# Ordering of the partition-sum, scores and route-transpose uses of the shared PSUM bank in the fused top-k mask and MoE kernel

A Trainium2 kernel in raw Bass, reviewed for correctness before it was run.

## The reference

~~~python
import numpy as np
import jax
import jax.numpy as jnp
def _softmax(x, axis=-1):
    return jax.nn.softmax(x, axis=axis)
def _gelu(x):
    return jax.nn.gelu(x, approximate=True)
def _silu(x):
    return jax.nn.silu(x)
def _sigmoid(x):
    return jax.nn.sigmoid(x)
def _layernorm(x, axis=-1, eps=1e-05):
    m = jnp.mean(x, axis=axis, keepdims=True)
    v = jnp.var(x, axis=axis, keepdims=True)
    return (x - m) / jnp.sqrt(v + eps)
def _scatter_add(tgt, idx, src, axis=0):
    return tgt.at[idx].add(src)
def _segment_sum(src, seg, n):
    return jax.ops.segment_sum(src, seg, n)
kernel_name = 'mk_adaln_ffn_d1_seqx_r2_c25687'
def setup_inputs(seed: int=0):
    np.random.seed(seed)
    _w = jnp.asarray
    def _rec_inputs():
        import jax
        import jax.numpy as jnp
        _rk = jax.random.key(seed)
        x = 8.748e-05 + 1 * jax.random.normal(jax.random.fold_in(_rk, 1), (4, 1024, 1024), jnp.float32)
        _lenS = 1024 - jax.random.randint(jax.random.fold_in(_rk, 7), (4,), 0, max(1, 1024 // 4) + 1, jnp.int32)
        _lenS2 = 1024 - jax.random.randint(jax.random.fold_in(_rk, 8), (4,), 0, max(1, 1024 // 4) + 1, jnp.int32)
        fside_BxSx1_0 = -0.00499425 + 1.0058 * jax.random.normal(jax.random.fold_in(_rk, 11), (4, 1024, 1), jnp.float32)
        cond_2048 = 0.00513981 + 1.0024 * jax.random.normal(jax.random.fold_in(_rk, 12), (4, 1024), jnp.float32)
        return (x, fside_BxSx1_0, cond_2048)
    x, fside_BxSx1_0, cond_2048 = _rec_inputs()
    def _L0_cond_setup():
        import jax, jax.numpy as jnp
        import numpy as np
        G, N, K = (16, 1024, 10240)
        key = jax.random.key(seed)
        k1, k2, k3 = jax.random.split(key, 3)
        return {'emb_s': jax.random.normal(k1, (G, N, 1), dtype=jnp.float32), 'emb_t': jax.random.normal(k2, (G, 1, N), dtype=jnp.float32), 'attention_weights': jax.random.normal(k3, (G, N, N), dtype=jnp.float32), 'k': K}
    _L0_cond_all = _L0_cond_setup()
    _L0_cond_in = {k: v for k, v in _L0_cond_all.items() if k in ()}
    del _L0_cond_all
    def _L0_ffn_setup():
        import jax, jax.numpy as jnp
        import numpy as np
        B, S, H = (4, 1024, 1024)
        E = 8
        F = H // E
        TOPK = 2
        LORA_R = 16
        LORA_SCALE = 1.0
        key = jax.random.key(seed)
        ks = jax.random.split(key, 7)
        x = jax.random.normal(ks[0], (B, S, H), dtype=jnp.float32)
        G = jax.random.normal(ks[1], (H, E), dtype=jnp.float32)
        gate_w = jax.random.normal(ks[2], (E, F, H), dtype=jnp.float32) * np.float32(np.sqrt(2.0 / H))
        up_w = jax.random.normal(ks[3], (E, F, H), dtype=jnp.float32) * np.float32(np.sqrt(2.0 / H))
        down_w = jax.random.normal(ks[4], (E, H, F), dtype=jnp.float32) * np.float32(np.sqrt(2.0 / F))
        lora_A = jax.random.normal(ks[5], (E, LORA_R, H), dtype=jnp.float32) * np.float32(np.sqrt(2.0 / H))
        lora_B = jax.random.normal(ks[6], (E, H, LORA_R), dtype=jnp.float32) * np.float32(np.sqrt(2.0 / LORA_R))
        return {'x': x, 'G': G, 'gate_w': gate_w, 'up_w': up_w, 'down_w': down_w, 'lora_A': lora_A, 'lora_B': lora_B}
    _L0_ffn_all = _L0_ffn_setup()
    _L0_ffn_in = {k: v for k, v in _L0_ffn_all.items() if k in ('G', 'gate_w', 'up_w', 'down_w', 'lora_A', 'lora_B')}
    del _L0_ffn_all
    return {'x': x, 'fside_BxSx1_0': fside_BxSx1_0, 'cond_2048': cond_2048, 'L0_ffn_G': _L0_ffn_in['G'], 'L0_ffn_gate_w': _L0_ffn_in['gate_w'], 'L0_ffn_up_w': _L0_ffn_in['up_w'], 'L0_ffn_down_w': _L0_ffn_in['down_w'], 'L0_ffn_lora_A': _L0_ffn_in['lora_A'], 'L0_ffn_lora_B': _L0_ffn_in['lora_B']}
def reference(x, fside_BxSx1_0, cond_2048, L0_ffn_G, L0_ffn_gate_w, L0_ffn_up_w, L0_ffn_down_w, L0_ffn_lora_A, L0_ffn_lora_B):
    import jax
    import jax.numpy as jnp
    def _L0_cond_ref(emb_s, emb_t, attention_weights, k):
        import jax, jax.numpy as jnp
        import numpy as np
        G, N, K = (16, 1024, 10240)
        g, n = (emb_s.shape[0], emb_s.shape[1])
        adj = emb_s * emb_t
        att = jax.nn.softmax(attention_weights, axis=-1) * (1.0 / np.sqrt(n).astype(np.float32))
        adj = adj * att
        diag = jnp.arange(n)
        adj = adj.at[:, diag, diag].set(-jnp.inf)
        flat = adj.reshape(g, n * n)
        _, idx = jax.lax.top_k(flat, k)
        rows = jnp.arange(g)[:, None]
        out = jnp.zeros((g, n * n), dtype=adj.dtype).at[rows, idx].set(1.0)
        return out.reshape(g, n, n)
    def _L0_ffn_ref(x, G, gate_w, up_w, down_w, lora_A, lora_B):
        import jax, jax.numpy as jnp
        import numpy as np
        B, S, H = (4, 1024, 1024)
        E = 8
        F = H // E
        TOPK = 2
        LORA_R = 16
        LORA_SCALE = 1.0
        scores = jax.nn.softmax(jnp.einsum('bsh,he->bse', x, G), axis=-1)
        value, indices = jax.lax.top_k(scores, TOPK)
        onehot = jax.nn.one_hot(indices, E, dtype=value.dtype)
        w = jnp.einsum('bsk,bske->bse', value, onehot)
        gate = jax.nn.silu(jnp.einsum('bsh,efh->bsef', x, gate_w))
        up = jnp.einsum('bsh,efh->bsef', x, up_w)
        gated = gate * up
        out = jnp.einsum('bsef,bse,ehf->bsh', gated, w, down_w)
        lr = jnp.einsum('bsh,erh->bser', x, lora_A)
        out = out + LORA_SCALE * jnp.einsum('bser,bse,ehr->bsh', lr, w, lora_B)
        return out
    x = x + _L0_ffn_ref(_L0_cond_ref(fside_BxSx1_0, cond_2048[:, None, :], x, 10240), L0_ffn_G, L0_ffn_gate_w, L0_ffn_up_w, L0_ffn_down_w, L0_ffn_lora_A, L0_ffn_lora_B)
    return x
_drawn_inputs = setup_inputs
def setup_inputs(seed=0):
    import zlib
    import numpy as np
    out = dict(_drawn_inputs(seed))
    spreads = {}
    factors = {'L0_ffn_gate_w': 2.778, 'L0_ffn_up_w': 2.766, 'L0_ffn_down_w': 2.764}
    for name, (base, spread) in spreads.items():
        noise = np.random.default_rng([zlib.crc32(name.encode()), seed]).standard_normal(out[name].shape)
        drawn = base * np.exp(spread * noise) if base else spread * noise
        out[name] = jnp.asarray(drawn.astype(out[name].dtype))
    for name, factor in factors.items():
        out[name] = (out[name] * factor).astype(out[name].dtype)
    return out
~~~

## The kernel before

This version failed with a data race:

~~~text
PsumBankConflict: PSUM bank conflict (core 0): DVE READ(pm) and the earlier PE WRITE(pm) both use PSUM bank 7, partitions 0-31, and nothing orders them: the earlier instruction is PE instruction #490 and engine DVE is only synchronized with PE instructions through #489. Two engines may not access one 2048-byte PSUM bank within the same 32-partition quadrant at the same time, reads included and whether or not their bytes overlap (here partitions 0-127 on PE and 0-127 on DVE): the bank is one single-ported RAM per partition and the hardware does not arbitrate. On trn2 the NEFF runs to completion and NRT reports TRAINIUM_NC_ERROR_TYPE_PSUM_COLLISION (NRT_EXEC_COMPLETED_WITH_ERR, code 1004), a colliding read can return corrupted data and a colliding Activation or DVE write is mostly dropped; measured for every pairing of a PE write, an Activation read or write and a DVE read or write in one block, clean across quadrants and across banks. Order the two with a semaphore wait, or put them on different banks. (neuron-cc's scheduler fences such pairs, in a pass concourse does not run; Tile serializes the accesses to each PSUM bank.)
Prior Instruction I-912 :  PE Matmult wait:S[dve_counted]>=R[PE_tmp_909] out=[dt.float32@pm_set+200:[[512, 128], [1, 1]]] in=[dt.float32@small_set+66:[[112, 128], [1, 1]], dt.float32@ones_set:[[128, 128], [1, 128]]] start_tensor_calc=True stop_tensor_calc=True tile_size=(128, 128) tile_position=(0, 0)  update:S[summed]++1
[cut]
~~~

~~~python
from contextlib import ExitStack
import concourse.bass as bass
from concourse import mybir
ALU = mybir.AluOpType
ACT = mybir.ActivationFunctionType
AX = mybir.AxisListType
F32 = mybir.dt.float32
F16 = mybir.dt.float16
BF16 = mybir.dt.bfloat16
I32 = mybir.dt.int32
U32 = mybir.dt.uint32
P = 128
K_TOP = 10240
SEARCH_STEPS = 10
DVE_COLS = 3072
GUESS = 7.17
SLOPE = 1.3 / 1.92
FLT_TINY = 2.0 ** -100
LOWEST = -3.4028234663852886e38
W_LIFT = 2.0 ** 14
TO_POWER = 2.0 ** 23 + 1.0
ROUTE_LIFT = 2.0 ** 12
def build(nc, x, side, cond, G, gate_w, up_w, down_w, lora_A, lora_B, out):
    B, S, H = x.shape
    E, F, _ = gate_w.shape
    R = lora_A.shape[1]
    C = S // P
    HT = H // P
    NJ = 2 * E + 1
    LORA = 2 * E
    NK = E + 1
    HALVES = 2
    TOK = S // HALVES
    CH = C // HALVES
    SLOTS = HALVES * NK
    N2 = H // TOK
    OUTS = C * N2
    PARTS = 3
    NV = C * S
    ACT_COLS = NV - DVE_COLS
    STEPS = SEARCH_STEPS
    ALONE = 5
    SUMS = STEPS + 2
    assert F == P and E * R == P and E == 8 and TOK == 512 and C == 8 and N2 == 2
    SLOT_SCALE = {1: (0, 1), 2: (2, 3), 3: (4, 5), 4: (6, 7)}
    SLOT_STEP = {5: 1, 6: 2, 7: 3, 8: 4}
    BANK_STEP = {0: 5, 1: 6, 2: 7, 3: 8, 4: 9, 5: 10}
    MASK_BANK, CHECK_BANK = 6, 7
    with ExitStack() as ctx:
        def sb(name, shape, dt):
            return ctx.enter_context(nc.sbuf_tensor(name, shape, dt))
        def ps(name, shape, dt=F32):
            return ctx.enter_context(nc.psum_tensor(name, shape, dt))
        def sem(name):
            return ctx.enter_context(nc.semaphore(name))
        w1_hi = sb("w1_hi", [P, HT, NJ, P], F16)
        w1_lo = sb("w1_lo", [P, HT, NJ, P], F16)
        g_parts = sb("g_parts", [P, HT, PARTS, E], BF16)
        wd = sb("wd", [P, NK, H], F32)
        maskT = sb("maskT", [P, HT, S], F16)
        mask = sb("mask", [P, NV], F16)
        v = sb("v", [P, C, S], F32)
        gated = sb("gated", [P, NK, TOK], F32)
        t_row = sb("t_row", [P, S], F32)
        stage = sb("stage", [P, 2, H], F32)
        act_out = sb("act_out", [P, 2, TOK], F32)
        ones = sb("ones", [P, P], F32)
        neg_half = sb("neg_half", [P, P], F32)
        ident = sb("ident", [P, P], F16)
        pick = sb("pick", [PARTS * E, NK, P], F16)
        wT = sb("wT", [PARTS * E, TOK], F16)
        w_parts = sb("w_parts", [P, C, PARTS, E], F16)
        small = sb("small", [P, 112], F32)
        v_flat = v[:, :, :].rearrange("p c s -> p (c s)")
        w_stage = maskT[:, :, :].rearrange("p a b -> p (a b)").bitcast(F32).rearrange(
            "p (n k) -> p n k", n=4)
        gated_flat = gated[:, :, :].rearrange("p a b -> p (a b)").bitcast(F16)
        half_hi = [gated_flat[:, i * H:(i + 1) * H] for i in range(2)]
        half_lo = [gated_flat[:, (2 + i) * H:(3 + i) * H] for i in range(2)]
        stage_flat = stage[:, :, :].rearrange("p a b -> p (a b)")
        ident32 = stage_flat[:, 0:P]
        g_raw = stage_flat[:, P:P + HT * E].rearrange("p (a e) -> p a e", a=HT)
        g_rest = stage_flat[:, 2 * P:2 * P + HT * E].rearrange("p (a e) -> p a e", a=HT)
        rt = act_out[:, :, :].rearrange("p a b -> p (a b)")
        def rt_part(i, dt=F32):
            return rt[:, i * C * E:(i + 1) * C * E].bitcast(dt).rearrange("p (c e) -> p c e", c=C)
        logits, top8, prob, onehot, rest = (rt_part(i) for i in (0, 1, 3, 4, 5))
        top_at = rt_part(2, U32)
        cells = [0]
        def cell(n=1):
            cells[0] += n
            assert cells[0] <= 112
            return small[:, cells[0] - n:cells[0]]
        descale = cell(NJ + 1)
        expert_no = cell(E)
        neg_max, row_sum, coef, side_t = cell(C), cell(C), cell(C), cell(C)
        z_route = cell(C)
        dve_cnt, act_cnt = cell(), cell()
        lo_pair, hi_pair, now_pair = cell(2), cell(2), cell(2)
        miss_pos, miss_neg = cell(2), cell(2)
        gap, width, t_sum, miss_all = cell(), cell(), cell(), cell()
        w_sum, w_c, w_d, w_scale = cell(2), cell(2), cell(2), cell(2)
        bit, code, cand, flip, keep = cell(), cell(), cell(), cell(), cell()
        part_cnt, all_cnt, eq_cnt, quota, carry, gt_all = (cell() for _ in range(6))
        neg_ones = cell()
        pg = ps("pg", [P, 2, TOK])
        pu = ps("pu", [P, 2, TOK])
        po = ps("po", [P, N2, TOK])
        pwb = ps("pwb", [P, TOK])
        pm = ps("pm", [P, TOK])
        scores = pm[:, 0:C * PARTS * E].rearrange("p (c k e) -> p c e k", c=C, k=PARTS)
        total = pm[:, 200:201]
        wT_ps = pm[0:PARTS * E, TOK // 2:TOK].bitcast(F16)
        turn_ps = pm[:, :].bitcast(F16).rearrange("p (t k) -> p t k", t=HT)
        w_banks = [b.bitcast(F16).rearrange("p (t k) -> p t k", t=HT)
                   for b in (pg[:, 0, :], pg[:, 1, :], pu[:, 0, :], pu[:, 1, :])]
        down_bank = po[:, :, :].rearrange("p a b -> p (a b)").rearrange("p (t k) -> p t k", t=HT)
        x_landed = [sem(f"x_landed{c}") for c in range(C)]
        t_landed, side_landed, g_landed = sem("t_landed"), sem("side_landed"), sem("g_landed")
        w_landed = [sem(f"w_landed{i}") for i in range(3)]
        consts_ready = sem("consts_ready")
        w_summed, w_scaled, hi_cut, w_cut = (sem(n) for n in ("w_summed", "w_scaled", "hi_cut", "w_cut"))
        w_turned, down_turned, w_stored = sem("w_turned"), sem("down_turned"), sem("w_stored")
        g_cut = sem("g_cut")
        max_ready, exp_done, v_scaled, diag_done = (
            sem(n) for n in ("max_ready", "exp_done", "v_scaled", "diag_done"))
        threshold_ready, dve_counted, act_counted, summed = (
            sem(n) for n in ("threshold_ready", "dve_counted", "act_counted", "summed"))
        mask_ready, mask_turned, maskT_ready = (sem(n) for n in ("mask_ready", "mask_turned", "maskT_ready"))
        scores_ready, logits_ready, probs_ready, route_ready, route_turned, route_stored = (
            sem(n) for n in ("scores_ready", "logits_ready", "probs_ready", "route_ready",
                             "route_turned", "route_stored"))
        gate_up_done, act_done, route_spread, gated_ready = (
            sem(n) for n in ("gate_up_done", "act_done", "route_spread", "gated_ready"))
        down_done, out_added = sem("down_done"), sem("out_added")
        residual_landed = [sem(f"residual_landed{i}") for i in range(2)]
        out_stored = [sem(f"out_stored{i}") for i in range(2)]
        x_rows = x.rearrange("b (p c) h -> b p c h", c=C)
        out_rows = out.rearrange("b (p c) h -> b p c h", c=C)
        side_rows = side.rearrange("b (p c) o -> b p (c o)", c=C)
        down_rows = down_w.rearrange("e (t p) f -> e p t f", p=P)
        lora_B_rows = lora_B.rearrange("e (t p) r -> p t e r", p=P)
        lora_A_rows = lora_A.rearrange("e r h -> (e r) h")
        def load_batch(q, n):
            q.dma_start(side_t, side_rows[n]).then_inc(side_landed, 16)
            q.dma_start(t_row[:, :], cond_rows(n)).then_inc(t_landed, 16)
            for c in range(C):
                q.dma_start(v[:, c, :], x_rows[n][:, c, :]).then_inc(x_landed[c], 16)
        def cond_rows(n):
            return cond[n].partition_broadcast(P)
        def act_counts(n, k):
            first = STEPS - ALONE
            if isinstance(n, int) and n == 0:
                return k - ALONE
            return first + STEPS * (n - 1) + k
        block = ctx.enter_context(nc.Block())
        @block.sync
        def _(sp):
            sp.dma_start(g_raw, G.rearrange("(t p) e -> p t e", p=P)).then_inc(g_landed, 16)
            def load_weights(e, lora):
                sp.wait_ge(w_cut, 2 * e)
                if lora:
                    sp.dma_start(w_stage[:, 0, :], lora_A_rows).then_inc(w_landed[0], 16)
                else:
                    sp.dma_start(w_stage[:, 0, :], gate_w[e]).then_inc(w_landed[0], 16)
                    sp.dma_start(w_stage[:, 1, :], up_w[e]).then_inc(w_landed[1], 16)
                sp.wait_ge(down_turned, e)
                tile = w_stage[:, 2, :]
                if lora:
                    for t in range(HT):
                        sp.dma_start(tile[:, t * P:(t + 1) * P].rearrange("p (e r) -> p e r", e=E),
                                     lora_B_rows[:, t]).then_inc(w_landed[2], 16)
                else:
                    sp.dma_start(tile.rearrange("p (t f) -> p t f", t=HT),
                                 down_rows[e]).then_inc(w_landed[2], 16)
            with sp.Fori(0, E) as e:
                load_weights(e, False)
            load_weights(E, True)
            sp.wait_ge(down_turned, NK)
            sp.wait_ge(g_cut, 1)
            def body(b):
                def load_residual(i):
                    sp.dma_start(stage[:, i % 2, :], x_rows[b][:, i, :]).then_inc(
                        residual_landed[i % 2], 16)
                for i in range(2):
                    sp.wait_ge(out_stored[i], 64 * b)
                    load_residual(i)
                for i in range(C):
                    sp.wait_ge(out_added, OUTS * b + N2 * (i + 1))
                    sp.dma_start(out_rows[b][:, i, :], stage[:, i % 2, :]).then_inc(
                        out_stored[i % 2], 16)
                    if i + 2 < C:
                        sp.wait_ge(out_stored[i % 2], 64 * b + 16 * (i // 2 + 1))
                        load_residual(i + 2)
            with sp.Fori(0, B) as b:
                body(b)
            for i in range(2):
                sp.wait_ge(out_stored[i], 64 * B)
        @block.gpsimd
        def _(pool):
            load_batch(pool, 0)
            nc.gpsimd.memset(ones[:, :], 1.0)
            nc.gpsimd.memset(neg_half[:, :], -0.5)
            nc.gpsimd.memset(ident[:, :], 0.0)
            nc.gpsimd.memset(neg_ones, -1.0)
            nc.gpsimd.memset(ident32, 0.0)
            nc.gpsimd.memset(pick[:, :, :], 0.0)
            nc.gpsimd.iota(expert_no.bitcast(I32), pattern=[[1, E]], base=0, channel_multiplier=0)
            pool.drain()
            for eye in (ident[:, :], ident32):
                nc.gpsimd.affine_select(out=eye, in_=eye, compare_op=ALU.not_equal, fill=1.0, base=0,
                                        pattern=[[-1, P]], channel_multiplier=1)
            for part in range(PARTS):
                eng = pick[:, 0:E, :]
                nc.gpsimd.affine_select(out=eng, in_=eng, compare_op=ALU.not_equal,
                                        fill=1.0 / ROUTE_LIFT, base=-part * E,
                                        pattern=[[-1, E], [0, P]], channel_multiplier=1)
                eng = pick[:, E, :].rearrange("p (e r) -> p e r", e=E)
                nc.gpsimd.affine_select(out=eng, in_=eng, compare_op=ALU.not_equal,
                                        fill=1.0 / ROUTE_LIFT, base=-part * E,
                                        pattern=[[-1, E], [0, R]], channel_multiplier=1)
                pool.drain()
            nc.gpsimd.tensor_copy(expert_no, expert_no.bitcast(I32))
            pool.drain()
            pool.sem_inc(consts_ready, 1)
            pool.wait_ge(g_landed, 16)
            rest_of = g_raw
            for part in range(PARTS):
                nc.gpsimd.tensor_copy(g_parts[:, :, part, :], rest_of)
                pool.drain()
                if part < PARTS - 1:
                    nc.gpsimd.tensor_tensor(g_rest, rest_of, g_parts[:, :, part, :], ALU.subtract)
                    pool.drain()
                    rest_of = g_rest
            pool.sem_inc(g_cut, 1)
            def diagonal(n):
                for c in range(C):
                    pool.wait_ge(v_scaled, C * n + c + 1)
                    nc.gpsimd.affine_select(out=v[:, c, :], in_=v[:, c, :], compare_op=ALU.not_equal,
                                            fill=LOWEST, base=c, pattern=[[-1, S]],
                                            channel_multiplier=C).then_inc(diag_done, 1)
            def one_bit(a, c_, d_):
                nc.gpsimd.tensor_scalar(c_, a, TO_POWER, 1.0, ALU.mult, ALU.mult)
                pool.drain()
                nc.gpsimd.tensor_tensor(d_, c_, a, ALU.subtract)
                pool.drain()
                nc.gpsimd.tensor_tensor(a, c_, d_, ALU.subtract)
                pool.drain()
            def cut(e, i):
                s, c_, d_, sc = (a[:, i:i + 1] for a in (w_sum, w_c, w_d, w_scale))
                pool.wait_ge(consts_ready, 1)
                pool.wait_ge(w_summed, 2 * e + i + 1)
                nc.gpsimd.tensor_scalar(s, s, FLT_TINY, 1.0 / W_LIFT, ALU.max, ALU.mult)
                pool.drain()
                one_bit(s, c_, d_)
                nc.gpsimd.tensor_tensor(sc, s, neg_ones, ALU.pow)
                pool.drain()
                one_bit(sc, c_, d_)
                nc.gpsimd.tensor_copy(descale[:, bass.ds(2 * e + i, 1)], s)
                pool.drain()
                pool.sem_inc(w_scaled, 1)
            def low(e, i):
                pool.wait_ge(consts_ready, 1)
                pool.wait_ge(hi_cut, 2 * e + i + 1)
                nc.gpsimd.tensor_scalar(w_stage[:, i, :], w_stage[:, i, :], w_scale[:, i:i + 1], 1.0,
                                        ALU.mult, ALU.mult)
                pool.drain()
                nc.gpsimd.tensor_tensor(half_lo[i], w_stage[:, i, :], half_hi[i],
                                        ALU.subtract).then_inc(w_cut, 1)
            def cut_weights(e, n_tiles):
                for i in range(n_tiles):
                    cut(e, i)
                for i in range(n_tiles):
                    if i == 0:
                        pool.wait_ge(w_turned, 4 * e)
                    low(e, i)
            with pool.Fori(0, E // 2) as e:
                cut_weights(e, 2)
            diagonal(0)
            with pool.Fori(E // 2, E) as e:
                cut_weights(e, 2)
            cut_weights(E, 1)
            with pool.Fori(1, B) as n:
                pool.wait_ge(consts_ready, 1)
                pool.wait_ge(mask_ready, n)
                load_batch(pool, n)
                diagonal(n)
        @block.tensor
        def _(pe):
            pe.wait_ge(consts_ready, 1)
            def sum_partitions(n, k, shared):
                pe.wait_ge(dve_counted, SUMS * n + k + 1)
                if shared:
                    pe.wait_ge(act_counted, act_counts(n, k))
                last = pe.matmul(total, ones[:, :], dve_cnt, start=True, stop=not shared)
                if shared:
                    last = pe.matmul(total, neg_half[:, :], act_cnt, start=False, stop=True)
                last.then_inc(summed, 1)
            def turn_weights(e, n_tiles):
                pe.wait_ge(w_stored, 5 * e)
                for i in range(n_tiles):
                    pe.wait_ge(hi_cut, 2 * e + i + 1)
                    for t in range(HT):
                        last = pe.transpose(w_banks[2 * i][:, t, :],
                                            half_hi[i][:, t * P:(t + 1) * P], ident[:, :])
                    last.then_inc(w_turned, 1)
                    pe.wait_ge(w_cut, 2 * e + i + 1)
                    for t in range(HT):
                        last = pe.transpose(w_banks[2 * i + 1][:, t, :],
                                            half_lo[i][:, t * P:(t + 1) * P], ident[:, :])
                    last.then_inc(w_turned, 1)
            def turn_down(e, landed):
                pe.wait_ge(w_landed[2], landed)
                for t in range(HT):
                    last = pe.transpose(down_bank[:, t, :], w_stage[:, 2, t * P:(t + 1) * P], ident32)
                last.then_inc(down_turned, 1)
            def turn_mask(n, c):
                pe.wait_ge(mask_ready, n + 1)
                pe.wait_ge(maskT_ready, C * n + c)
                for t in range(HT):
                    last = pe.transpose(turn_ps[:, t, :],
                                        mask[:, c * S + t * P:c * S + (t + 1) * P], ident[:, :])
                last.then_inc(mask_turned, 1)
            with pe.Fori(0, E // 2) as e:
                turn_weights(e, 2)
                turn_down(e, 16 * (e + 1))
            sum_partitions(0, 0, False)
            with pe.Fori(E // 2, E) as e:
                turn_weights(e, 2)
                turn_down(e, 16 * (e + 1))
                sum_partitions(0, e - (E // 2 - 1), False)
            turn_weights(E, 1)
            turn_down(E, 16 * (E + HT))
            sum_partitions(0, ALONE, False)
            for k in range(ALONE + 1, STEPS + 1):
                sum_partitions(0, k, True)
            sum_partitions(0, STEPS + 1, False)
            for c in range(C):
                turn_mask(0, c)
            pe.wait_ge(g_cut, 1)
            def body(b, more):
                pe.wait_ge(maskT_ready, C * (b + 1))
                for c in range(C):
                    for t in range(HT):
                        last = pe.matmul(pm[:, c * PARTS * E:(c + 1) * PARTS * E],
                                         maskT[:, t, c * P:(c + 1) * P],
                                         g_parts[:, t, :, :].rearrange("p k e -> p (k e)"),
                                         start=(t == 0), stop=(t == HT - 1))
                last.then_inc(scores_ready, 1)
                if more:
                    sum_partitions(b + 1, 0, False)
                def first_layer(tile, bank, half):
                    for t in range(HT):
                        for w in (w1_hi, w1_lo):
                            last = pe.matmul(bank, w[:, t, tile, :],
                                             maskT[:, t, half * TOK:(half + 1) * TOK],
                                             start=(t == 0 and w is w1_hi),
                                             stop=(t == HT - 1 and w is w1_lo))
                    return last
                def spread_route(half, k):
                    pe.wait_ge(route_stored, HALVES * b + half + 1)
                    pe.wait_ge(gated_ready, SLOTS * b + NK * half + k)
                    pe.matmul(pwb[:, :], pick[:, k, :], wT[:, :], start=True,
                              stop=True).then_inc(route_spread, 1)
                for half in range(HALVES):
                    for s in range(NK):
                        slot = NK * half + s
                        pe.wait_ge(gated_ready, SLOTS * b + max(slot - 1, 0))
                        last = first_layer(2 * s, pg[:, slot % 2, :], half)
                        if s >= 1:
                            spread_route(half, s - 1)
                        if more and half == 0 and s - 1 in SLOT_STEP:
                            sum_partitions(b + 1, SLOT_STEP[s - 1], True)
                        if s < E:
                            last = first_layer(2 * s + 1, pu[:, slot % 2, :], half)
                        else:
                            pass
                        if s < E:
                            last.then_inc(gate_up_done, 1)
                        if s == 0:
                            pe.wait_ge(route_ready, b + 1)
                            for c in range(CH):
                                last = pe.transpose(
                                    wT_ps[:, c * P:(c + 1) * P],
                                    w_parts[:, half * CH + c, :, :].rearrange("p k e -> p (k e)"),
                                    ident[:, :])
                            last.then_inc(route_turned, 1)
                    spread_route(half, E)
                    for c in range(CH):
                        for n in range(N2):
                            bank = CH * N2 * half + N2 * c + n
                            pe.wait_ge(out_added, OUTS * b + max(bank - 1, 0))
                            for k in range(NK):
                                if c == 0 and n == 0 and k in (0, NK - 2, NK - 1):
                                    pe.wait_ge(gated_ready, SLOTS * b + NK * half + max(k + 1, NK - 2))
                                last = pe.matmul(po[:, n, :], gated[:, k, c * P:(c + 1) * P],
                                                 wd[:, k, n * TOK:(n + 1) * TOK],
                                                 start=(k == 0), stop=(k == NK - 1))
                            last.then_inc(down_done, 1)
                            if not more:
                                continue
                            if half == 0:
                                k_at = bank - 1
                                if k_at == -1:
                                    sum_partitions(b + 1, max(SLOT_STEP.values()), True)
                                elif k_at in BANK_STEP:
                                    sum_partitions(b + 1, BANK_STEP[k_at], True)
                                elif k_at == MASK_BANK:
                                    sum_partitions(b + 1, STEPS + 1, False)
                            else:
                                turn_mask(b + 1, bank - CH * N2)
            with pe.Fori(0, B - 1) as b:
                body(b, True)
            body(B - 1, False)
        @block.scalar
        def _(act):
            def exponentials(n):
                for c in range(C):
                    act.wait_ge(max_ready, 2 * n + c // CH + 1)
                    nc.scalar.activation(v[:, c, :], v[:, c, :], ACT.Exp, bias=neg_max[:, c:c + 1],
                                         accum_out=row_sum[:, c:c + 1]).then_inc(exp_done, 1)
            def count(n, k):
                act.wait_ge(diag_done, C * (n + 1))
                act.wait_ge(threshold_ready, act_threshold(n, k))
                nc.scalar.activation(mask[:, DVE_COLS:NV], v_flat[:, DVE_COLS:NV], ACT.Sign,
                                     bias=now_pair[:, 0:1], scale=-1.0,
                                     accum_out=act_cnt).then_inc(act_counted, 1)
            def act_threshold(n, k):
                return STEPS * n + k
            def store_mask(n, c):
                act.wait_ge(mask_turned, C * n + c + 1)
                nc.scalar.copy(maskT[:, :, c * P:(c + 1) * P], turn_ps).then_inc(maskT_ready, 1)
            def cut_high(e, n_tiles):
                for i in range(n_tiles):
                    act.wait_ge(w_landed[i], 16 * (e + 1))
                    if i == 0:
                        act.wait_ge(w_turned, 4 * e)
                    nc.scalar.activation(half_hi[i], w_stage[:, i, :], ACT.Abs,
                                         accum_out=w_sum[:, i:i + 1]).then_inc(w_summed, 1)
                for i in range(n_tiles):
                    act.wait_ge(w_scaled, 2 * e + i + 1)
                    nc.scalar.activation(half_hi[i], w_stage[:, i, :], ACT.Copy,
                                         scale=w_scale[:, i:i + 1]).then_inc(hi_cut, 1)
            def store_weights(e, n_tiles):
                for i in range(n_tiles):
                    for j, w in enumerate((w1_hi, w1_lo)):
                        act.wait_ge(w_turned, 4 * e + 2 * i + j + 1)
                        nc.scalar.copy(w[:, :, bass.ds(2 * e + i, 1), :].rearrange("p t o k -> p t (o k)"),
                                       w_banks[2 * i + j]).then_inc(w_stored, 1)
                act.wait_ge(down_turned, e + 1)
                nc.scalar.copy(wd[:, bass.ds(e, 1), :].rearrange("p o h -> p (o h)"),
                               po[:, :, :].rearrange("p a b -> p (a b)")).then_inc(w_stored, 1)
            with act.Fori(0, E // 4) as e:
                cut_high(e, 2)
                store_weights(e, 2)
            exponentials(0)
            with act.Fori(E // 4, E) as e:
                cut_high(e, 2)
                store_weights(e, 2)
            cut_high(E, 1)
            store_weights(E, 1)
            for k in range(ALONE + 1, STEPS + 1):
                count(0, k)
            for c in range(C):
                store_mask(0, c)
            def body(b, more):
                if more:
                    exponentials(b + 1)
                act.wait_ge(logits_ready, b + 1)
                nc.scalar.activation(prob, logits, ACT.Exp).then_inc(probs_ready, 1)
                for half in range(HALVES):
                    for s in range(NK):
                        slot = NK * half + s
                        if slot == 0:
                            act.wait_ge(route_ready, b + 1)
                        act.wait_ge(gate_up_done, SLOTS * b + slot + 1)
                        act.wait_ge(gated_ready, SLOTS * b + max(slot - 1, 0))
                        nc.scalar.activation(act_out[:, slot % 2, :], pg[:, slot % 2, :],
                                             ACT.Silu if s < E else ACT.Copy,
                                             scale=descale[:, 2 * s:2 * s + 1]).then_inc(act_done, 1)
                        if s == 0:
                            act.wait_ge(route_turned, HALVES * b + half + 1)
                            nc.scalar.copy(wT[:, :], wT_ps).then_inc(route_stored, 1)
                        if more and half == 0 and s in SLOT_STEP:
                            count(b + 1, SLOT_STEP[s])
                    if more and half == 0:
                        for bank in BANK_STEP:
                            count(b + 1, BANK_STEP[bank])
                    if more and half == 1:
                        for c in range(C):
                            store_mask(b + 1, c)
            with act.Fori(0, B - 1) as b:
                body(b, True)
            body(B - 1, False)
        @block.vector
        def _(dve):
            V = nc.vector
            V.memset(bit, 0.0)
            dve.wait_ge(consts_ready, 1)
            def maxima(n):
                for c in range(C):
                    dve.wait_ge(x_landed[c], 16 * (n + 1))
                    last = V.tensor_reduce(neg_max[:, c:c + 1], v[:, c, :], AX.X, ALU.max, negate=True)
                    if c % CH == CH - 1:
                        last.then_inc(max_ready, 1)
            def side_sum(n):
                dve.wait_ge(side_landed, 16 * (n + 1))
                dve.wait_ge(t_landed, 16 * (n + 1))
                V.tensor_reduce(t_sum, t_row[:, :], AX.X, ALU.add, apply_absolute_value=True)
                V.tensor_reduce(dve_cnt, side_t, AX.X, ALU.add,
                                apply_absolute_value=True).then_inc(dve_counted, 1)
            def coefficients(n):
                dve.wait_ge(exp_done, C * (n + 1))
                V.reciprocal(coef, row_sum)
                dve.drain()
                V.scalar_tensor_tensor(coef, coef, 1.0 / float(S) ** 0.5, side_t, ALU.mult, ALU.mult)
                dve.drain()
            def scale(n, c):
                V.scalar_tensor_tensor(v[:, c, :], v[:, c, :], coef[:, c:c + 1], t_row[:, :],
                                       ALU.mult, ALU.mult).then_inc(v_scaled, 1)
            def first_threshold(n):
                dve.wait_ge(summed, SUMS * n + 1)
                now = now_pair[:, 0:1]
                V.scalar_tensor_tensor(now, total, GUESS / (float(S) ** 3.5), t_sum,
                                       ALU.mult, ALU.mult)
                V.memset(lo_pair[:, 0:1], 0.0)
                V.memset(lo_pair[:, 1:2], 3.0 * K_TOP)
                V.memset(hi_pair[:, 1:2], -float(K_TOP))
                dve.drain()
                V.tensor_scalar(hi_pair[:, 0:1], now, 8.0, None, ALU.mult)
            def next_threshold(n, k, shared):
                dve.wait_ge(summed, SUMS * n + k + 1)
                now, miss = now_pair[:, 0:1], now_pair[:, 1:2]
                V.tensor_scalar(miss, total, (P * ACT_COLS / 2 if shared else 0) - float(K_TOP), None,
                                ALU.add)
                dve.drain()
                for flag, op in ((miss_pos, ALU.is_ge), (miss_neg, ALU.is_lt)):
                    V.tensor_scalar(flag.bitcast(I32), miss.to_broadcast([P, 2]), 0.0, None, op)
                dve.drain()
                V.copy_predicated(lo_pair, miss_pos.bitcast(I32), now_pair)
                V.copy_predicated(hi_pair, miss_neg.bitcast(I32), now_pair)
                dve.drain()
                if k == 1:
                    V.tensor_scalar(gap, miss, SLOPE / K_TOP, -0.4, ALU.mult, ALU.max)
                    V.tensor_scalar(width, miss_pos[:, 0:1].bitcast(I32), 0.002, -0.001,
                                    ALU.mult, ALU.add)
                    dve.drain()
                    V.scalar_tensor_tensor(gap, gap, 1.0, width, ALU.min, ALU.add)
                    dve.drain()
                    V.scalar_tensor_tensor(now, gap, now, now, ALU.mult, ALU.add)
                else:
                    V.tensor_tensor(gap, lo_pair[:, 1:2], hi_pair[:, 1:2], ALU.subtract)
                    V.tensor_tensor(width, hi_pair[:, 0:1], lo_pair[:, 0:1], ALU.subtract)
                    dve.drain()
                    V.reciprocal(gap, gap)
                    dve.drain()
                    V.tensor_tensor(gap, gap, lo_pair[:, 1:2], ALU.mult)
                    dve.drain()
                    V.scalar_tensor_tensor(now, gap, width, lo_pair[:, 0:1], ALU.mult, ALU.add)
            def step(n, k, shared, before_shared):
                if k == 1:
                    first_threshold(n)
                else:
                    next_threshold(n, k - 1, before_shared)
                dve.drain()
                dve.sem_inc(threshold_ready, 1)
                if k == 1:
                    dve.wait_ge(diag_done, C * (n + 1))
                cols = DVE_COLS if shared else NV
                V.tensor_scalar(mask[:, 0:cols], v_flat[:, 0:cols], now_pair[:, 0:1], None,
                                ALU.is_ge, ALU.add, accum_out=dve_cnt).then_inc(dve_counted, 1)
            def make_mask(n):
                next_threshold(n, STEPS, True)
                dve.drain()
                V.tensor_scalar(mask[:, :], v_flat, lo_pair[:, 0:1], None,
                                ALU.is_ge, ALU.add, accum_out=dve_cnt).then_inc(dve_counted, 1)
            def spread(cnt, table):
                for q in range(4):
                    V.tensor_copy(table[0:32, P + 32 * q:P + 32 * (q + 1)],
                                  cnt[32 * q:32 * (q + 1), :].to_broadcast([32, 32]))
                dve.drain()
                V.transpose(table[0:32, 0:P], table[0:32, P:2 * P])
                dve.drain()
                for q in range(1, 4):
                    V.tensor_copy(table[32 * q:32 * (q + 1), 0:P], table[0:32, 0:P])
                dve.drain()
            def general_mask(n):
                table = t_row
                as_int = lambda a: a.bitcast(I32)
                V.memset(as_int(bit), -2 ** 31)
                V.memset(as_int(code), 0)
                dve.drain()
                with dve.Fori(0, 32):
                    V.tensor_tensor(as_int(cand), as_int(code), as_int(bit), ALU.bitwise_or)
                    dve.drain()
                    V.tensor_scalar(as_int(flip), as_int(cand), 31, -1, ALU.arith_shift_right,
                                    ALU.bitwise_xor)
                    dve.drain()
                    V.tensor_scalar(as_int(flip), as_int(flip), -2 ** 31, None, ALU.bitwise_or)
                    dve.drain()
                    V.tensor_tensor(as_int(cand), as_int(cand), as_int(flip), ALU.bitwise_xor)
                    dve.drain()
                    V.tensor_scalar(mask[:, :], v_flat, cand, None, ALU.is_ge, ALU.add,
                                    accum_out=part_cnt)
                    dve.drain()
                    spread(part_cnt, table)
                    V.tensor_reduce(all_cnt, table[:, 0:P], AX.X, ALU.add)
                    dve.drain()
                    V.tensor_scalar(as_int(keep), all_cnt, float(K_TOP), -1.0, ALU.is_ge, ALU.mult)
                    dve.drain()
                    V.tensor_tensor(as_int(keep), as_int(keep), as_int(bit), ALU.bitwise_and)
                    dve.drain()
                    V.tensor_tensor(as_int(code), as_int(code), as_int(keep), ALU.bitwise_or)
                    V.tensor_scalar(bit.bitcast(U32), bit.bitcast(U32), 1, None,
                                    ALU.logical_shift_right)
                    dve.drain()
                V.tensor_scalar(as_int(flip), as_int(code), 31, -1, ALU.arith_shift_right,
                                ALU.bitwise_xor)
                dve.drain()
                V.tensor_scalar(as_int(flip), as_int(flip), -2 ** 31, None, ALU.bitwise_or)
                dve.drain()
                V.tensor_tensor(as_int(cand), as_int(code), as_int(flip), ALU.bitwise_xor)
                dve.drain()
                V.tensor_scalar(mask[:, :], v_flat, cand, None, ALU.is_gt, ALU.add, accum_out=part_cnt)
                dve.drain()
                spread(part_cnt, table)
                V.tensor_reduce(gt_all, table[:, 0:P], AX.X, ALU.add)
                V.tensor_scalar(mask[:, :], v_flat, cand, None, ALU.is_equal, ALU.add,
                                accum_out=eq_cnt)
                dve.drain()
                spread(eq_cnt, table)
                V.tensor_tensor_scan(table[:, P:2 * P], table[:, 0:P], table[:, 0:P], 0.0,
                                     ALU.add, ALU.max)
                dve.drain()
                V.tensor_tensor(table[:, 0:P], table[:, P:2 * P], ident[:, :], ALU.mult)
                dve.drain()
                V.tensor_reduce(quota, table[:, 0:P], AX.X, ALU.add)
                dve.drain()
                V.tensor_tensor(quota, eq_cnt, quota, ALU.subtract)
                dve.drain()
                V.tensor_tensor(quota, quota, gt_all, ALU.subtract)
                dve.drain()
                V.tensor_scalar(quota, quota, float(K_TOP), None, ALU.add)
                V.memset(carry, 0.0)
                dve.drain()
                for c in range(C):
                    tie = mask[:, c * S:(c + 1) * S]
                    V.tensor_tensor_scan(table[:, :], tie, tie, carry, ALU.add, ALU.max)
                    dve.drain()
                    V.tensor_copy(carry, table[:, S - 1:S])
                    V.scalar_tensor_tensor(tie, table[:, :], quota, tie, ALU.is_le, ALU.mult)
                    dve.drain()
                    V.scalar_tensor_tensor(tie, v[:, c, :], cand, tie, ALU.is_gt, ALU.add)
                    dve.drain()
            def check_mask(n):
                dve.wait_ge(summed, SUMS * n + STEPS + 2)
                V.tensor_scalar(miss_all, total, -float(K_TOP), None, ALU.add)
                dve.drain()
                missed = dve.value_load(miss_all[0:1, :].bitcast(I32))
                with dve.If(missed != 0):
                    general_mask(n)
                dve.drain()
                dve.sem_inc(mask_ready, 1)
            maxima(0)
            side_sum(0)
            coefficients(0)
            for c in range(C):
                scale(0, c)
            for k in range(1, STEPS + 1):
                step(0, k, k > ALONE, k - 1 > ALONE)
            make_mask(0)
            check_mask(0)
            def route(b):
                dve.wait_ge(scores_ready, b + 1)
                V.tensor_reduce(logits, scores, AX.X, ALU.add)
                dve.drain()
                for c in range(C):
                    V.max(top8[:, c, :], logits[:, c, :])
                dve.drain()
                for c in range(C):
                    V.max_index(top_at[:, c, :], top8[:, c, :], logits[:, c, :])
                dve.drain()
                V.tensor_tensor(logits, logits, top8[:, :, 0:1].to_broadcast([P, C, E]),
                                ALU.subtract).then_inc(logits_ready, 1)
                number = expert_no.unsqueeze(1).to_broadcast([P, C, E])
                V.tensor_tensor(onehot, number, top_at[:, :, 0:1].to_broadcast([P, C, E]), ALU.is_equal)
                V.tensor_tensor(rest, number, top_at[:, :, 1:2].to_broadcast([P, C, E]), ALU.is_equal)
                dve.drain()
                V.tensor_tensor(onehot, onehot, rest, ALU.add)
                dve.wait_ge(probs_ready, b + 1)
                V.tensor_reduce(z_route, prob, AX.X, ALU.add)
                dve.drain()
                V.reciprocal(z_route, z_route)
                V.scalar_tensor_tensor(rest, prob, ROUTE_LIFT, onehot, ALU.mult, ALU.mult)
                dve.drain()
                V.tensor_tensor(rest, rest, z_route.unsqueeze(2).to_broadcast([P, C, E]), ALU.mult)
                dve.drain()
                for part in range(PARTS):
                    last = V.tensor_copy(w_parts[:, :, part, :], rest)
                    if part < PARTS - 1:
                        dve.drain()
                        V.tensor_tensor(rest, rest, w_parts[:, :, part, :], ALU.subtract)
                        dve.drain()
                last.then_inc(route_ready, 1)
            def gate(b, half, s):
                slot = NK * half + s
                h_act = act_out[:, slot % 2, :]
                dve.wait_ge(act_done, SLOTS * b + slot + 1)
                if s < E:
                    V.scalar_tensor_tensor(h_act, pu[:, slot % 2, :], descale[:, 2 * s + 1:2 * s + 2],
                                           h_act, ALU.mult, ALU.mult)
                    dve.drain()
                dve.wait_ge(route_spread, SLOTS * b + slot + 1)
                V.tensor_tensor(gated[:, s, :], h_act, pwb[:, :], ALU.mult).then_inc(gated_ready, 1)
            def add_output(b, bank):
                tile, n = bank // N2, bank % N2
                dve.wait_ge(down_done, OUTS * b + bank + 1)
                if n == 0:
                    dve.wait_ge(residual_landed[tile % 2], 64 * b + 16 * (tile // 2 + 1))
                part = stage[:, tile % 2, n * TOK:(n + 1) * TOK]
                V.tensor_tensor(part, po[:, n, :], part, ALU.add).then_inc(out_added, 1)
            def body(b, more):
                if more:
                    maxima(b + 1)
                    side_sum(b + 1)
                route(b)
                for half in range(HALVES):
                    for s in range(NK):
                        if more and half == 0:
                            if s == min(SLOT_SCALE):
                                coefficients(b + 1)
                            for c in SLOT_SCALE.get(s, ()):
                                scale(b + 1, c)
                        if s >= 1:
                            gate(b, half, s - 1)
                        if more and half == 0 and s in SLOT_STEP:
                            step(b + 1, SLOT_STEP[s], True, True)
                    gate(b, half, E)
                    for j in range(CH * N2):
                        if more and half == 0:
                            if j in BANK_STEP:
                                step(b + 1, BANK_STEP[j], True, True)
                            if j == MASK_BANK:
                                make_mask(b + 1)
                            if j == CHECK_BANK:
                                add_output(b, j)
                                check_mask(b + 1)
                                continue
                        add_output(b, CH * N2 * half + j)
            with dve.Fori(0, B - 1) as b:
                body(b, True)
            body(B - 1, False)
_INS = ['x', 'fside_BxSx1_0', 'cond_2048', 'L0_ffn_G', 'L0_ffn_gate_w', 'L0_ffn_up_w',
        'L0_ffn_down_w', 'L0_ffn_lora_A', 'L0_ffn_lora_B']
_OUTS = [((4, 1024, 1024), 'float32')]
def kernel(**inputs):
    import numpy as _np
    import concourse.bacc as _bacc
    from concourse import mybir as _mybir
    from concourse.bass_utils import run_bass_kernel_spmd as _run
    nc = _bacc.Bacc("TRN2", target_bir_lowering=False, num_devices=1)
    arrays, args = {}, []
    for name in _INS:
        a = _np.ascontiguousarray(inputs[name])
        arrays[f"in_{name}_dram"] = a
        args.append(nc.dram_tensor(f"in_{name}_dram", a.shape, _mybir.dt.from_np(a.dtype),
                                   kind="ExternalInput").ap())
    for i, (shape, dtype) in enumerate(_OUTS):
        dt = _mybir.dt.from_np(_np.dtype(dtype))
        args.append(nc.dram_tensor(f"out_{i}_dram", shape, dt, kind="ExternalOutput").ap())
    build(nc, *args)
    r = _run(nc, [arrays], core_ids=[0])
    return r.results[0]["out_0_dram"]
~~~

## The change

The kernel overlaps the threshold search for batch b+1 with the expert layers of batch b. The partition total, routing scores, route transposes and mask transposes all share the PSUM tile `pm`. This version issues the first partition sum of the next batch ahead of the scores matmuls, so that `scores_ready` covers both. It also holds the second half's route transposes until the next mask is checked. The vector engine now publishes the side sum before the row maxima, so the tensor engine gets its operand early.

~~~diff
--- before.py
+++ after.py
@@ -339,17 +339,17 @@
                 turn_mask(0, c)
             pe.wait_ge(g_cut, 1)
             def body(b, more):
                 pe.wait_ge(maskT_ready, C * (b + 1))
+                if more:
+                    sum_partitions(b + 1, 0, False)
                 for c in range(C):
                     for t in range(HT):
                         last = pe.matmul(pm[:, c * PARTS * E:(c + 1) * PARTS * E],
                                          maskT[:, t, c * P:(c + 1) * P],
                                          g_parts[:, t, :, :].rearrange("p k e -> p (k e)"),
                                          start=(t == 0), stop=(t == HT - 1))
                 last.then_inc(scores_ready, 1)
-                if more:
-                    sum_partitions(b + 1, 0, False)
                 def first_layer(tile, bank, half):
                     for t in range(HT):
                         for w in (w1_hi, w1_lo):
                             last = pe.matmul(bank, w[:, t, tile, :],
@@ -378,8 +378,10 @@
                         if s < E:
                             last.then_inc(gate_up_done, 1)
                         if s == 0:
                             pe.wait_ge(route_ready, b + 1)
+                            if more and half == 1:
+                                pe.wait_ge(mask_ready, b + 2)
                             for c in range(CH):
                                 last = pe.transpose(
                                     wT_ps[:, c * P:(c + 1) * P],
                                     w_parts[:, half * CH + c, :, :].rearrange("p k e -> p (k e)"),
@@ -505,11 +507,11 @@
                         last.then_inc(max_ready, 1)
             def side_sum(n):
                 dve.wait_ge(side_landed, 16 * (n + 1))
                 dve.wait_ge(t_landed, 16 * (n + 1))
-                V.tensor_reduce(t_sum, t_row[:, :], AX.X, ALU.add, apply_absolute_value=True)
                 V.tensor_reduce(dve_cnt, side_t, AX.X, ALU.add,
                                 apply_absolute_value=True).then_inc(dve_counted, 1)
+                V.tensor_reduce(t_sum, t_row[:, :], AX.X, ALU.add, apply_absolute_value=True)
             def coefficients(n):
                 dve.wait_ge(exp_done, C * (n + 1))
                 V.reciprocal(coef, row_sum)
                 dve.drain()
@@ -720,10 +722,10 @@
                 part = stage[:, tile % 2, n * TOK:(n + 1) * TOK]
                 V.tensor_tensor(part, po[:, n, :], part, ALU.add).then_inc(out_added, 1)
             def body(b, more):
                 if more:
+                    side_sum(b + 1)
                     maxima(b + 1)
-                    side_sum(b + 1)
                 route(b)
                 for half in range(HALVES):
                     for s in range(NK):
                         if more and half == 0:
~~~

## The check

The check is the build for the chip, then a run in the instruction-level simulator with its race detector on. The run must end, and the outputs must be finite and agree with the reference within bounds. The ways it can end:

A. it passes
B. a data race: two accesses to the same memory (SBUF, PSUM or DRAM) that nothing orders, a PSUM bank conflict among them
C. a semaphore race: a wait that different increments can meet, or an increment or clear that is not ordered with a wait and can change what the wait sees
D. deadlock or hang: instructions wait on each other for ever, whether the build finds the cycle, the simulator stops, or the run times out
E. NaN or inf turns up in an output or on the way
F. wrong values: finite, but they differ from the reference by more than the check allows
G. a read of memory that was never written or still holds another tile's data, or an access out of bounds
H. the build refuses the kernel: no space, an operand or instruction that the hardware rules do not allow, or a check of the builder such as low-precision accumulation
I. the chip stops the program with an error

## The review, before the run

**The reported conflict.** PE instruction #490 was `sum_partitions(b + 1, 0, False)`, issued after the scores matmuls while DVE reduced `scores`. It now comes first, and DVE waits `scores_ready` on the last scores matmul, so PE program order covers both writes.
- `total` is column 200 and the scores end at column 192. The Trainium skill's PSUM page says a starting matmul clears written-bits over the bank but keeps the data, so `first_threshold` still reads the sum.
- The early sum waits `dve_counted >= 12(b+1)+1`, which `side_sum(b + 1)` supplies. That needs only the Pool loads behind `mask_ready >= b+1`, so there is no cycle.

**Other users of bank 7.**
- The half-0 route transposes wait `route_ready`, so DVE has finished with `scores`.
- ACT's `wT_ps` copy reaches DVE through `route_stored`, `spread_route` and `route_spread` before step 1 reads `total` at s=5.
- The half-1 transposes now wait `mask_ready >= b+2`. DVE would signal it after bank 7 of half 0, whose sum PE has already issued, so the wait adds no cycle.
- `turn_mask` and `store_mask` alternate on `mask_turned` and `maskT_ready`. The next body waits `C * (b + 1)`.

**Reordered `side_sum`.** `t_sum` is now written after the increment, but only DVE reads it, many drains later. `dve_cnt` is rewritten only after `summed`. There are 12 `dve_counted` increments per batch (1+10+1), matching SUMS. `act_counts` gives 5+10b+k, matching five solo-free counts in batch 0 and ten later.

**Other buffers.**
- `pg` and `pu` alternate banks behind `gated_ready >= 18b+slot-1`; `pwb` is rewritten after `gated_ready`.
- The `rt` scratch lies in `act_out` slot 0, and ACT waits `route_ready` before overwriting it.
- `gated` reuses the weight halves only after their transposes.
- `w_parts` is rewritten only after `scores_ready`, which follows the earlier transposes in PE order.

**`gate_up_done`, counted per slot.** This handshake deserves the least trust. ACT loops over all NK=9 slots of each half and waits `act.wait_ge(gate_up_done, SLOTS * b + slot + 1)`, so it expects 18 increments per body. PE has one producer:

`if s < E: last.then_inc(gate_up_done, 1)`

For s=8, the LoRA slot, PE runs `first_layer(2 * s, pg...)`, takes `else: pass`, and increments nothing. That is 8 per half, not 9, and no other instruction increments this semaphore.

With b=0, half 0:
- PE raises `gate_up_done` to 8 for slots 0 to 7.
- ACT serves slots 0 to 7, then at slot 8 waits for 9.
- DVE's `gate(b, half, E)` waits `act_done >= 9`, which ACT never gives.
- PE passes `spread_route(half, E)`, which needs `gated_ready >= 8`. In the first down bank at k=8 it waits `gated_ready >= max(9, 7) = 9`, which DVE never gives.

The next increment would come from half 1, slot 0, which lies behind PE's blocked wait. SP is also stuck on `out_added`. The wait can never be met, on the first trip. The earlier version stopped in `route(0)`, before slot 8, so this count had not been exercised. The change leaves these lines untouched.

**Could something fail earlier?** The previous run got through setup to PE #490. Between there and slot 8 the bank-7, `pg`, `pu`, `pwb`, `act_out`, `v` and mask hand-offs above are all ordered. Each of these compute semaphores has one incrementing engine. Operand shapes are unchanged from code that already built. Numerics and outputs are not reached.

Chances: A 2%, B 4%, C 1%, D 90%, E 0.5%, F 1%, G 0.5%, H 0.5%, I 0.5%.

Forecast: D

## The result

The version deadlocked.

~~~text
DeadlockException: Deadlock detected!
simulate(): machine quiescent with 9 timeline(s) still parked — deadlock:
  core 0 I-108: parked on SemWait { wait: SyncWait { sync_type: semaphore, id: 145, ant_name: Some("out_added"), wait_mode: sem_ge_reg, wait_value: None, wait_reg: Some("SP_tmp_105") }, receive_overhead_ns: 0 }
  core 0 I-1290: parked on DeviceAcquire { device: Engine { engine: PE, component: WAIT_STAGE }, role: OTHER, parts: DeviceParts { mask: 65535, mode: 0 } }
  core 0 I-1290: parked on SemWait { wait: SyncWait { sync_type: semaphore, id: 143, ant_name: Some("gated_ready"), wait_mode: sem_ge_reg, wait_value: None, wait_reg: Some("PE_tmp_1287") }, receive_overhead_ns: 29 }
  core 0 I-1292: parked on DeviceAcquire { device: Engine { engine: PE, component: WAIT_STAGE }, role: OTHER, parts: DeviceParts { mask: 65535, mode: 0 } }
  core 0 I-3121: parked on SemWait { wait: SyncWait { sync_type: semaphore, id: 140, ant_name: Some("gate_up_done"), wait_mode: sem_ge_reg, wait_value: None, wait_reg: Some("Activation_tmp_3118") }, receive_overhead_ns: 4 }
  core 0 I-3931: parked on SemWait { wait: SyncWait { sync_type: semaphore, id: 141, ant_name: Some("act_done"), wait_mode: sem_ge_reg, wait_value: None, wait_reg: Some("DVE_tmp_3928") }, receive_overhead_ns: 11 }
  core 0 I-4591: parked on SemWait { wait: SyncWait { sync_type: semaphore, id: 131, ant_name: Some("mask_ready"), wait_mode: sem_ge_reg, wait_value: None, wait_reg: Some("Pool_Pool___fori_456_i_snap_459") }, receive_overhead_ns: 8 }
  Core 0: PE waits for DVE, DVE waits for ACT, ACT waits for PE.
  The program has branches, so an instruction said to be still to come may never run.
  Core 0: PE is stuck at I-1290 (Matmult, kernel.py:398): gated_ready (Sem143) is 8 and must be >= 9. DVE I-3793 (TensorTensor, kernel.py:716) adds 1 on each pass of its loop, and DVE is stuck in that loop at I-3931; 35 more instructions would add to it.
  Core 0: DVE is stuck at I-3931 (EventSemaphore, just before kernel.py:716): act_done (Sem141) is 8 and must be >= 9. ACT I-3055 (Activation, kernel.py:480) adds 1 on each pass of its loop, and ACT is stuck in that loop at I-3121; 35 more instructions would add to it.
  Core 0: ACT is stuck at I-3121 (EventSemaphore, just before kernel.py:480): gate_up_done (Sem140) is 8 and must be >= 9. PE I-947 (Matmult, kernel.py:355) adds 1 on each pass of its loop, and PE is stuck in that loop at I-1290; 31 more instructions would add to it.
[cut]
~~~

## The repair

A later version passed the same check. Against the failing version:

~~~diff
--- before.py
+++ after.py
@@ -367,16 +367,14 @@
                         slot = NK * half + s
                         pe.wait_ge(gated_ready, SLOTS * b + max(slot - 1, 0))
                         last = first_layer(2 * s, pg[:, slot % 2, :], half)
+                        if s == E:
+                            last.then_inc(gate_up_done, 1)
                         if s >= 1:
                             spread_route(half, s - 1)
                         if more and half == 0 and s - 1 in SLOT_STEP:
                             sum_partitions(b + 1, SLOT_STEP[s - 1], True)
                         if s < E:
-                            last = first_layer(2 * s + 1, pu[:, slot % 2, :], half)
-                        else:
-                            pass
-                        if s < E:
-                            last.then_inc(gate_up_done, 1)
+                            first_layer(2 * s + 1, pu[:, slot % 2, :], half).then_inc(gate_up_done, 1)
                         if s == 0:
                             pe.wait_ge(route_ready, b + 1)
                             if more and half == 1:
~~~

## Which parts matter

Each of these was run through the same check:

- only the part of the repair at lines 370 to 370 (from `if s >= 1:`) of the failing version: passed the check
- only the part of the repair at lines 375 to 379 (from `last = first_layer(2 * s + 1, pu[:, slot % 2, :], half)`) of the failing version: deadlocked, as before

## Why

**The fault.** One handshake is counted differently at its two ends. ACT runs `for s in range(NK):` in each half, with NK = 9, and waits `act.wait_ge(gate_up_done, SLOTS * b + slot + 1)` on every slot. It therefore expects 18 increments per body. PE is the only engine that increments the semaphore, under `if s < E:` and `last.then_inc(gate_up_done, 1)`, with E = 8. The LoRA slot s = 8 runs `first_layer(2 * s, pg[:, slot % 2, :], half)`, takes `else:` / `pass`, and signals nothing. PE supplies 16 increments per body.

**Order of events in the first body, b = 0, half = 0.**
- In PE's code order, slots 0 to 7 raise `gate_up_done` to 8. Slot 8 issues its matmuls without an increment. The down banks follow, and only after them half 1, slot 0, whose increment would be the ninth.
- ACT serves slots 0 to 7 and raises `act_done` to 8. At slot 8 it waits for `gate_up_done` >= 9.
- DVE finishes `gate` for slots 0 to 7 and raises `gated_ready` to 8. In `gate(b, half, E)` it waits for `act_done` >= 9.
- PE passes `spread_route(half, E)`, which needs 8. In the first down bank the wait is `max(k + 1, NK - 2)`: 7 at k = 0, 8 at k = 7 and 9 at k = 8. PE stops at k = 8.

The possible ninth increment of `gate_up_done` stands behind the PE matmul that waits for DVE. DVE waits for ACT, and ACT waits for that increment. The tool prints the same three values: `gated_ready (Sem143) is 8 and must be >= 9`, and likewise `act_done` and `gate_up_done`. SP on `out_added` and Pool on `mask_ready` are followers, since DVE makes both increments only further on.

The tool's tallies fit the count. It names one adder and "31 more" for `gate_up_done`, and one and "35 more" for `act_done`. Those are 32 and 36, or 16 and 18 for each of the two traced bodies (the loop and the tail).

**What the change did.** The diff did not create the fault, because the increment is already missing in the earlier version. That run stopped on the `pm` conflict at PE #490, the sum right after the 64 scores matmuls and ahead of every expert slot in PE's order; DVE was then still in `route(0)`. This run raises no bank conflict up to the stall.

**The repair.** The part at line 370 adds `if s == E:` and `last.then_inc(gate_up_done, 1)`. It attaches the missing increment to the last `pg` matmul of the LoRA slot. Each half then gives nine, and the increment marks the data that ACT reads. That part alone passed the check, outputs included, and the counts now agree at both ends, so it cures the fault and does not merely quiet the checker.

The part at lines 375 to 379 folds the `s < E` increment onto the `first_layer` call and drops the empty `else`. The increments for s < 8 stay the same, and that part alone deadlocked as before. It is tidying.

**Not settled.** Putting the increment into the existing `else` in place of `pass` would mark the same matmul, since `last` is not reassigned in between. That was not run.

## On a chip

The fault would do harm on a chip: no instruction that can still run would raise any of the three semaphores, so the kernel would never finish and should end in the runtime's exec timeout. This rests on the code's counts and on the Trainium skill's "Debugging Trainium Hangs" page, which names unsatisfiable semaphore waits as a cause of kernel hangs; no chip run is shown.

## The review in hindsight

The review was right in the letter, the semaphore, the trip and the values. The deciding step was to count both ends of `gate_up_done` over a full half: "That is 8 per half, not 9, and no other instruction increments this semaphore." It then followed the shortage through `act_done` to PE's k = 8 wait in the first down bank. The tool shows PE, DVE and ACT each at 8 of 9 at those places, and SP on `out_added` as predicted.

It also looked past the lines of the diff and saw that the earlier run had stopped before slot 8, so that run was no evidence for this count.

Its claim that the hand-offs up to that point were ordered fits what followed: with only the missing increment added, the same check passed. One phrase, "five solo-free counts in batch 0", is hard to read; it means ACT's counts for k = 6 to 10, and the arithmetic is correct.

## What to carry to other kernels

When a loop's last trip is special, count increments and waits on each semaphore separately for that trip, on every engine that runs the loop. Here, with `NK = E + 1` and no other signal, a signal under `if s < E` against a wait under `range(NK)` is one short per run of the loop.

A run that stops early says nothing about the code after its stopping point. After a fix for one failure, trace the newly reachable handshakes too, even where the diff leaves them untouched.
